# A change to a kernel

A Trainium2 kernel in raw Bass. Each change is traced through the code before it is run; then its result is given, and at the end why.

## The inputs

From the reference program:

~~~python
kernel_name = 'mk_recurrent_d1_jaxref_r8_6d21a3'
_drawn_inputs = setup_inputs
def setup_inputs(seed: int=0):
    np.random.seed(seed)
    _w = jnp.asarray
    def _L0_attn_setup():
        import math
        import jax, jax.numpy as jnp
        import numpy as np
        D_MODEL = 128
        N_HEADS = 16
        D_K = D_MODEL // N_HEADS
        THETA = 10000.0
        def _rope(t, cos, sin):
            B, H, S, d = t.shape
            tp = t.reshape(B, H, S, d // 2, 2)
            even, odd = (tp[..., 0], tp[..., 1])
            r_even = even * cos - odd * sin
            r_odd = even * sin + odd * cos
            return jnp.stack([r_even, r_odd], axis=-1).reshape(B, H, S, d)
        key = jax.random.key(seed)
        k1, k2, k3 = jax.random.split(key, 3)
        B, S = (2, 256)
        x = jax.random.normal(k1, (B, S, D_MODEL), dtype=jnp.float32)
        std_qkv = math.sqrt(2.0 / (D_MODEL + 3 * D_MODEL))
        std_out = math.sqrt(2.0 / (D_MODEL + D_MODEL))
        w_qkv = jnp.clip(jax.random.normal(k2, (3 * D_MODEL, D_MODEL), dtype=jnp.float32) * std_qkv, -3 * std_qkv, 3 * std_qkv)
        b_qkv = jnp.zeros((3 * D_MODEL,), dtype=jnp.float32)
        w_out = jnp.clip(jax.random.normal(k3, (D_MODEL, D_MODEL), dtype=jnp.float32) * std_out, -3 * std_out, 3 * std_out)
        b_out = jnp.zeros((D_MODEL,), dtype=jnp.float32)
        return {'x': x, 'w_qkv': w_qkv, 'b_qkv': b_qkv, 'w_out': w_out, 'b_out': b_out}
    _L0_attn_in = _L0_attn_setup()
    def _L0_ffn_setup():
        import jax, jax.numpy as jnp
        import numpy as np
        EPS = 1e-05
        def _quantize(W):
            gamma = jnp.mean(jnp.abs(W))
            return jnp.clip(jnp.round(W / (gamma + EPS)), -1.0, 1.0)
        key = jax.random.key(seed)
        k_x, k_w1, k_b1, k_w2, k_b2 = jax.random.split(key, 5)
        n_embd = 128
        d_ff = 4 * n_embd
        B, S = (4, 512)
        bound1 = 1.0 / np.sqrt(n_embd)
        bound2 = 1.0 / np.sqrt(d_ff)
        x = jax.random.normal(k_x, (B, S, n_embd), dtype=jnp.float32)
        W1 = jax.random.uniform(k_w1, (d_ff, n_embd), jnp.float32, -bound1, bound1)
        b1 = jax.random.uniform(k_b1, (d_ff,), jnp.float32, -bound1, bound1)
        W2 = jax.random.uniform(k_w2, (n_embd, d_ff), jnp.float32, -bound2, bound2)
        b2 = jax.random.uniform(k_b2, (n_embd,), jnp.float32, -bound2, bound2)
        return {'x': x, 'W1': W1, 'b1': b1, 'W2': W2, 'b2': b2}
    _L0_ffn_in = _L0_ffn_setup()
    _d = {'L0_attn_x': _L0_attn_in['x'], 'L0_attn_w_qkv': _L0_attn_in['w_qkv'], 'L0_attn_b_qkv': _L0_attn_in['b_qkv'], 'L0_attn_w_out': _L0_attn_in['w_out'], 'L0_attn_b_out': _L0_attn_in['b_out'], 'L0_ffn_W1': _L0_ffn_in['W1'], 'L0_ffn_b1': _L0_ffn_in['b1'], 'L0_ffn_W2': _L0_ffn_in['W2'], 'L0_ffn_b2': _L0_ffn_in['b2']}
    _x0 = _d['L0_attn_x']
    _d['L0_attn_x'] = jax.random.normal(jax.random.fold_in(jax.random.key(seed), 1), (16, 256, 128), dtype=_x0.dtype)
    del _x0
    return _d
def setup_inputs(seed=0):
    import zlib
    import numpy as np
    out = dict(_drawn_inputs(seed))
    spreads = {'L0_attn_b_qkv': (0.0, 0.1), 'L0_attn_b_out': (0.0, 0.1)}
    factors = {'L0_ffn_b1': 8.0, 'L0_ffn_b2': 200.0}
    for name, (base, spread) in spreads.items():
        noise = np.random.default_rng([zlib.crc32(name.encode()), seed]).standard_normal(out[name].shape)
        drawn = base * np.exp(spread * noise) if base else spread * noise
        out[name] = jnp.asarray(drawn.astype(out[name].dtype))
    for name, factor in factors.items():
        out[name] = (out[name] * factor).astype(out[name].dtype)
    return out
~~~

## The kernel

This version passes the check below. Parts that the changes do not touch are left out, as marked.

~~~python
from contextlib import ExitStack
import concourse.bass as bass
from concourse import mybir
F32 = mybir.dt.float32
BF16 = mybir.dt.bfloat16
F16 = mybir.dt.float16
ALU = mybir.AluOpType
ACT = mybir.ActivationFunctionType
AX_X = mybir.AxisListType.X
P = 128
DK = 8
QUAD = 32
LN_EPS = 1e-5
Q_EPS = 1e-5
SUM_EPS = 1e-8
MASKED = -1e30
PARTS = 3
ROWS = DK * PARTS * PARTS
SHIFT_ROWS = ROWS + PARTS
AHEAD = 4
STEPS = 12
PASS1 = 16
PASS2 = 33
def attention_ffn_gate(nc, x, w_qkv_t, b_qkv_all, w_out_t, b_out_col, w1_t, w1_rows, b1_cols,
                       w2_t, w2_rows, b2_col, ident_in, mask_in, rope_in, out):
    B, S, D = x.shape
    T = S // P
    H = D // DK
    F = w1_t.shape[1]
    FB = F // P
    G = H // 4
    SCALE = float(DK) ** -0.5
    NT = B * T
    HEADW = DK + 1
    assert T == 2 and D == P and G == 4 and FB == 4 and 3 * G == STEPS
    UNITS = [(g, kb, qb) for g in range(G) for kb, qb in ((0, 0), (0, 1), (1, 1))]
    NU = len(UNITS)
    with ExitStack() as ctx:
        def sb(name, shape, dt=F32):
            return ctx.enter_context(nc.sbuf_tensor(name, shape, dt))
        def sem(name):
            return ctx.enter_context(nc.semaphore(name))
# ... lines 43 to 50 left out
        wout = sb("wout", [P, D])
        bout = sb("bout", [P, 1])
# ... lines 53 to 63 left out
        w2q = sb("w2q", [P, FB, D])
# ... lines 65 to 70 left out
        xnT = sb("xnT", [P, 2, S])
# ... lines 72 to 86 left out
        mT = sb("mT", [PARTS * H, S], BF16)
        probs = sb("probs", [P, NU, 4, P])
        oT = sb("oT", [P, G, S])
        lsum = sb("lsum", [P, T, H])
        linv = sb("linv", [P, T, H])
        onorm = sb("onorm", [P, T, D])
        onT = sb("onT", [P, S])
        hT = sb("hT", [P, FB, S])
        zh = sb("zh", [P, S])
        th = sb("th", [P, S])
        gT = sb("gT", [P, AHEAD, S])
        sg = sb("sg", [P, S])
        res = sb("res", [P, 2, T, D])
        s1 = ctx.enter_context(nc.psum_tensor("s1", [P, 2, 512], F32))
        s2 = ctx.enter_context(nc.psum_tensor("s2", [P, 2, 512], F32))
        pv = ctx.enter_context(nc.psum_tensor("pv", [P, 2, 512], F32))
        misc = ctx.enter_context(nc.psum_tensor("misc", [P, 2, 512], F32))
# ... lines 104 to 108 left out
        shifts_loaded = sem("shifts_loaded")
# ... lines 110 to 122 left out
        xnT_ready = sem("xnT_ready")
        xnT_hi_ready = sem("xnT_hi_ready")
        xnT_lo_ready = sem("xnT_lo_ready")
        qkv_ps = sem("qkv_ps")
        qk_ready = sem("qk_ready")
        v_ready = sem("v_ready")
# ... lines 129 to 137 left out
        partsT_ready = sem("partsT_ready")
        s1_ps = sem("s1_ps")
        max_ready = sem("max_ready")
        shift_step = sem("shift_step")
        mT_ps = sem("mT_ps")
        mT_ready = sem("mT_ready")
# ... lines 144 to 149 left out
        o_ps = sem("o_ps")
        sum_ready = sem("sum_ready")
        onorm_ready = sem("onorm_ready")
        onT_ps = sem("onT_ps")
        onT_ready = sem("onT_ready")
        h_ps = sem("h_ps")
        h_ready = sem("h_ready")
        z_ps = sem("z_ps")
        zh_ready = sem("zh_ready")
        tanh_ready = sem("tanh_ready")
        g_ready = sem("g_ready")
        s_ps = sem("s_ps")
        sg_ready = sem("sg_ready")
        sgT_ps = sem("sgT_ps")
        res_ready = sem("res_ready")
        JOBS = [
            (0, "xnT", [(xnT_ready, 1, 1), (xnT_hi_ready, 1, 1)]),
            (1, "qkv0", [(qk_ready, 2, 1), (v_ready, 2, 1)]),
            (49, "o0", [(onorm_ready, 1, 1)]),
            (49, "o1", [(onorm_ready, 1, 1)]),
            (51, "onT", [(onT_ready, 1, 1)]),
            (3, "qkv1", [(qk_ready, 2, 2), (v_ready, 2, 2)]),
            (52, "proj", [(sg_ready, 1, 1)]),
            (40, "h1", [(h_ready, FB, 4)]),
            (29, "shift", [(mT_ready, 1, 1)]),
            (54, "back", [(res_ready, 1, 1)]),
            (42, "z", [(zh_ready, 1, 1)]),
            (33, "h0", [(h_ready, FB, 2)]),
            (10, "partsq", [(partsT_ready, 2, 1)]),
            (10, "partsk", [(partsT_ready, 2, 2)]),
        ]
        assert all(a[0] % STEPS <= b[0] % STEPS for a, b in zip(JOBS, JOBS[1:]))
        BANK = {name: n % 2 for n, (_, name, _) in enumerate(JOBS)}
        assert (BANK["o0"], BANK["o1"]) == (0, 1)
        NJ = len(JOBS)
        def at_step(table, step, t, known):
            for row in table:
                lag = row[0] // STEPS
                if row[0] % STEPS == step and 0 <= known - lag < B:
                    yield t - lag, known - lag, row
        def iterations(eng, body):
            for t in range(AHEAD):
                body(t, t)
            with eng.Fori(AHEAD, B - AHEAD + 1, AHEAD) as t0:
                for j in range(AHEAD):
                    body(t0 + j, AHEAD + j)
            for t in range(B, B + AHEAD):
                body(t, t)
        FIRST_PASS = [(PASS1 + u, u) for u in range(NU)]
        SECOND_PASS = [(PASS2 + u, u) for u in range(NU)]
        scratch = nc.dram_tensor("scratch", [2, 2, PARTS, D, S], BF16, kind="Internal").ap()
        block = ctx.enter_context(nc.Block())
        @block.sync
        def _(sp):
            half = NT // 2
            xt = x.rearrange("b (i p) d -> p (b i) d", p=P)
            sp.dma_start(xs[:, 0:half, :], xt[:, 0:half, :]).then_inc(x_loaded[0], 16)
            for dst, src in ((ident, ident_in), (mask, mask_in), (rope, rope_in)):
                sp.dma_start(dst[:], src).then_inc(consts_loaded, 16)
            for dst, src in ((wqkv, w_qkv_t), (bqkv, b_qkv_all), (wout, w_out_t), (bout, b_out_col),
                             (w1, w1_t), (w1n, w1_rows), (w2, w2_t), (w2n, w2_rows), (b1, b1_cols),
# ... lines 211 to 213 left out
            sp.wait_ge(stack_ones, 1)
            def spread(b, kb, side):
                sp.wait_ge(partsT_ready, 2 * b + side + 1)
                sp.dma_start(scratch[kb % 2, side].rearrange("c p s -> p c s"), partsT[:, side, :, :]
                             ).then_inc(spread_out[side], 16)
            def stack(b, kb, side):
                sp.wait_ge(spread_out[side], 16 * (b + 1))
                if side == 0:
                    src = scratch[kb % 2, 0].rearrange("c (d h) s -> (c d) (h s)", d=DK)
# ... lines 223 to 226 left out
                for n in range(PARTS):
                    rows = slice(DK * PARTS * n, DK * PARTS * (n + 1))
                    sp.dma_start(kstack[rows, kb % AHEAD, :, :].rearrange("p h s -> p (h s)"),
                                 scratch[kb % 2, 1].rearrange("c (d h) s -> d c (h s)", d=DK)
                                 ).then_inc(stacks_loaded[kb % 2], 16)
            def shift(b, kb):
                sp.wait_ge(mT_ready, b + 1)
                for c in range(PARTS):
                    sp.dma_start(qstack[ROWS + c:ROWS + c + 1, kb % AHEAD, :, :],
                                 mT[H * c:H * (c + 1), :]).then_inc(shifts_loaded, 16)
            def store(b, kb):
                sp.wait_ge(res_ready, b + 1)
                sp.dma_start(out[bass.ds(b, 1), :, :].rearrange("o (i p) d -> p (o i) d", p=P),
                             res[:, kb % 2, :, :]).then_inc(stored[kb % 2], 16)
            WORK = [(29, shift), (55, store), (10, spread, 0), (11, spread, 1), (11, stack, 0), (11, stack, 1)]
            def iteration(t, known):
                for step in range(STEPS):
                    for b, kb, (_, what, *args) in at_step(WORK, step, t, known):
                        what(b, kb, *args)
            iterations(sp, iteration)
            for s in stored:
                sp.wait_ge(s, 16 * B // 2)
        @block.tensor
        def _(pe):
            pe.wait_ge(abs_ready, 3)
            nc.tensor.matmul(misc[:, 0, 0:2], ones[:, :], wabs[:, :], start=True, stop=True).then_inc(gamma_sum, 1)
            pe.wait_ge(weights_ready, 2)
            pe.wait_ge(consts_ready, 2)
            pe.wait_ge(pv_zeroed, 1)
            pe.wait_ge(weights_loaded, 160)
            def job_bank(n, t, known):
                for back in range(2, 4 * NJ, 2):
                    m, it = (n - back) % NJ, (n - back) // NJ
                    lag = JOBS[m][0] // STEPS
                    if 0 <= known + it - lag < B:
                        for s, per, at in JOBS[m][2]:
                            pe.wait_ge(s, per * (t + it - lag) + at)
                        return
            def job(n, t, known, name, b, kb):
                bank = misc[:, BANK[name], :]
                job_bank(n, t, known)
                buf = kb % AHEAD
                if name == "xnT":
                    pe.wait_ge(xn_ready, 2 * b + 2)
                    for i in range(T):
                        mm = nc.tensor.transpose(bank[:, P * i:P * (i + 1)], xn[:, i, :], ident[:, :])
                    mm.then_inc(xnT_ps, 1)
                elif name in ("qkv0", "qkv1"):
                    i = int(name[-1])
                    pe.wait_ge(xnT_ready, b + 1)
                    nc.tensor.matmul(bank[:, 0:3 * D], xnT[:, kb % 2, P * i:P * (i + 1)], wqkv[:, :],
                                     start=True, stop=True).then_inc(qkv_ps, 1)
                elif name in ("partsq", "partsk"):
                    side = name == "partsk"
                    pe.wait_ge(part_lo, b + 1)
                    dst = bank.bitcast(BF16).rearrange("p (c s) -> p c s", s=S)
                    for c in range(PARTS):
                        for i in range(T):
                            mm = nc.tensor.transpose(dst[:, c, P * i:P * (i + 1)], parts[:, c, i, int(side), :],
                                                     ident_bf[:, :])
                    mm.then_inc(partsT_ps, 1)
                elif name == "shift":
                    pe.wait_ge(shift_step, 4 * b + 4)
                    dst = bank.bitcast(BF16)
                    for i in range(T):
                        mm = nc.tensor.transpose(dst[:, P * i:P * (i + 1)],
                                                 mparts[:, i, :, :].rearrange("p c h -> p (c h)"), ident_bf[:, :])
                    mm.then_inc(mT_ps, 1)
                elif name in ("h0", "h1"):
                    pe.wait_ge(xnT_lo_ready, b + 1)
                    pe.wait_ge(xnT_hi_ready, b + 1)
                    for f in range(2):
                        w = w1q[:, P * (2 * int(name[-1]) + f):P * (2 * int(name[-1]) + f + 1)]
                        for k, part in enumerate((xnT_hi, xnT_lo)):
                            mm = nc.tensor.matmul(bank[:, S * f:S * (f + 1)], w, part[:, buf, :],
                                                  start=k == 0, stop=k == 1)
                    mm.then_inc(h_ps, 1)
                elif name == "z":
                    pe.wait_ge(h_ready, FB * b + FB)
                    for f in range(FB // 2):
                        nc.tensor.matmul(bank[:, 0:S], w2q[:, f, :], hT[:, f, :], start=f == 0, stop=False)
                elif name in ("o0", "o1"):
                    i = int(name[-1])
                    pe.wait_ge(oT_ready, G * b + G)
                    for g in range(G):
                        mm = nc.tensor.transpose(bank[:, P * g:P * (g + 1)], oT[:, g, P * i:P * (i + 1)], ident[:, :])
                    mm.then_inc(o_ps, 1)
                elif name == "onT":
                    pe.wait_ge(onorm_ready, b + 1)
                    for i in range(T):
                        mm = nc.tensor.transpose(bank[:, P * i:P * (i + 1)], onorm[:, i, :], ident[:, :])
                    mm.then_inc(onT_ps, 1)
                elif name == "proj":
                    pe.wait_ge(onT_ready, b + 1)
                    nc.tensor.matmul(bank[:, 0:S], wout[:, :], onT[:, :], start=True, stop=True).then_inc(s_ps, 1)
                elif name == "back":
                    pe.wait_ge(sg_ready, b + 1)
                    for i in range(T):
                        mm = nc.tensor.transpose(bank[:, P * i:P * (i + 1)], sg[:, P * i:P * (i + 1)], ident[:, :])
                    mm.then_inc(sgT_ps, 1)
            def z_rest(b, kb):
                for f in range(FB // 2, FB):
                    mm = nc.tensor.matmul(misc[:, BANK["z"], 0:S], w2q[:, f, :], hT[:, f, :], start=False, stop=f == FB - 1)
                mm.then_inc(z_ps, 1)
            def pass1(b, kb, u):
                g, key, query = UNITS[u]
                if u == 0:
                    pe.wait_ge(stacks_loaded[kb % 2], 16 * (1 + PARTS) // 2 * (b - kb % 2) + 16 * (1 + PARTS))
                if kb > 0 or u >= 2:
                    pe.wait_ge(max_ready, NU * b + u - 1)
                bank = s1[:, u % 2, :]
                diagonal = key == query
                if diagonal:
                    nc.tensor.matmul(bank.rearrange("p (h k) -> p h k", h=4), ident_bf[:, :],
                                     mask_bf[:, :].unsqueeze(1).broadcast_to([P, 4, P]), start=True, stop=False)
                for j in range(4):
                    h = 4 * g + j
                    mm = nc.tensor.matmul(bank[:, P * j:P * (j + 1)],
                                          qstack[0:ROWS, kb % AHEAD, h, P * query:P * (query + 1)],
                                          kstack[0:ROWS, kb % AHEAD, h, P * key:P * (key + 1)],
                                          start=not diagonal, stop=not diagonal or j == 3)
                mm.then_inc(s1_ps, 1)
            def pass2(b, kb, u):
                g, key, query = UNITS[u]
                if u == 0:
                    pe.wait_ge(shifts_loaded, 16 * PARTS * (b + 1))
                if kb > 0 or u >= 2:
                    pe.wait_ge(exp_ready, NU * b + u - 1)
                for j in range(4):
                    h = 4 * g + j
                    mm = nc.tensor.matmul(s2[:, u % 2, P * j:P * (j + 1)],
                                          kstack[0:SHIFT_ROWS, kb % AHEAD, h, P * key:P * (key + 1)],
                                          qstack[0:SHIFT_ROWS, kb % AHEAD, h, P * query:P * (query + 1)],
                                          start=True, stop=True)
                mm.then_inc(s2_ps, 1)
            def weigh(b, kb, g):
                pe.wait_ge(causal_ready, 2 * G * b + 2 * g + 2)
                pe.wait_ge(exp_ready, NU * b + 3 * g + 3)
                pe.wait_ge(v_ready, 2 * b + 2)
                if kb > 0 or g >= 2:
                    pe.wait_ge(oT_ready, G * b + g - 1)
                for j in range(4):
                    nc.tensor.matmul(pv[QUAD * j:QUAD * j + HEADW, g % 2, 0:S], vaug[:, kb % AHEAD, 0, 4 * g + j, :],
                                     probs[:, 3 * g:3 * g + 2, j, :], start=True, stop=False)
                for j in range(4):
                    mm = nc.tensor.matmul(pv[QUAD * j:QUAD * j + HEADW, g % 2, P:S], vaug[:, kb % AHEAD, 1, 4 * g + j, :],
                                          probs[:, 3 * g + 2, j, :], start=False, stop=True)
                mm.then_inc(pv_ps, 1)
            WEIGH = [(PASS2 + 3 * g + 5, weigh, g) for g in range(G)] + [(43, z_rest)]
            def iteration(t, known):
                for step in range(STEPS):
                    for b, kb, (_, u) in at_step(FIRST_PASS, step, t, known):
                        pass1(b, kb, u)
                    for b, kb, (_, u) in at_step(SECOND_PASS, step, t, known):
                        pass2(b, kb, u)
                    for b, kb, row in at_step(JOBS, step, t, known):
                        job(JOBS.index(row), t, known, row[1], b, kb)
                    for b, kb, (_, what, *args) in at_step(WEIGH, step, t, known):
                        what(b, kb, *args)
            iterations(pe, iteration)
        @block.vector
        def _(dve):
            dve.memset(ones[:, :], 1.0).then_inc(abs_ready, 1)
            dve.memset(kstack[64:96, :, :, :], 1.0).then_inc(stack_ones, 1)
            dve.memset(vaug[:, :, :, :, DK:HEADW], 1.0).then_inc(v_ones, 1)
            dve.memset(pv[:, :, :], 0.0).then_inc(pv_zeroed, 1)
            dve.memset(mparts[:, :, :, :], 0.0).then_inc(mmax_ready, 1)
            dve.wait_ge(consts_loaded, 48)
            dve.tensor_copy(ident_bf[:, :], ident[:, :]).then_inc(consts_ready, 1)
            dve.tensor_copy(mask_bf[:, :], mask[:, :]).then_inc(consts_ready, 1)
            dve.wait_ge(weights_loaded, 160)
            nc.vector.tensor_reduce(wabs[:, 0:1], w1n[:, :, :], axis=mybir.AxisListType.XY, op=ALU.add,
                                    apply_absolute_value=True).then_inc(abs_ready, 1)
            nc.vector.tensor_reduce(wabs[:, 1:2], w2n[:, :], axis=AX_X, op=ALU.add,
                                    apply_absolute_value=True).then_inc(abs_ready, 1)
            dve.wait_ge(gamma_sum, 1)
            dve.tensor_scalar(gam[:, :], misc[:, 0, 0:2], 1.0 / (F * D), Q_EPS, ALU.mult, ALU.add).then_inc(quant_step, 1)
            dve.wait_ge(quant_step, 1)
            dve.tensor_scalar(thr[:, 0, :], gam[:, :], 0.5, None, ALU.mult).then_inc(quant_step, 1)
            dve.tensor_scalar(thr[:, 1, :], gam[:, :], -0.5, None, ALU.mult).then_inc(quant_step, 1)
            dve.wait_ge(quant_step, 3)
            w2flat = w2[:, :, :].rearrange("p f d -> p (f d)")
            w2qflat = w2q[:, :, :].rearrange("p f d -> p (f d)")
            for n, (w, q) in enumerate(((w1[:, :], w1q[:, :]), (w2flat, w2qflat))):
                dve.tensor_scalar(lowq[:, n, :], w, thr[:, 1, n:n + 1], None, ALU.is_lt).then_inc(quant_step, 1)
                dve.wait_ge(quant_step, 4 + n)
                nc.vector.scalar_tensor_tensor(q, w, thr[:, 0, n:n + 1], lowq[:, n, :], ALU.is_gt,
# ... lines 414 to 427 left out
            def maxima(b, kb, u):
                g, key, query = UNITS[u]
                dve.wait_ge(s1_ps, NU * b + u + 1)
                if u == 0 and kb > 1:
                    dve.wait_ge(shift_step, 4 * (b - 1))
                slot = {(0, 0): 0, (1, 1): 1, (0, 1): 2}[(key, query)]
                nc.vector.tensor_reduce(mx[:, kb % 2, slot, 4 * g:4 * g + 4], s1[:, u % 2, :].rearrange("p (h k) -> p h k", h=4),
                                        axis=AX_X, op=ALU.max).then_inc(max_ready, 1)
            def normalise(b, kb):
                if kb > 0:
                    dve.wait_ge(xnT_ps, b)
                for i in range(T):
                    tile = T * b + i
                    ti = bass.ds(tile, 1)
                    dve.tensor_scalar(xn[:, i:i + 1, :], xs[:, ti, :], mv_of(tile), rstd_of(tile),
                                      ALU.subtract, ALU.mult).then_inc(xn_ready, 1)
            def mv_of(tile):
                return mv[:, bass.ds(tile, 1), 0]
            def rstd_of(tile):
                return rstd[:, bass.ds(tile, 1)]
            def qkv(b, kb, i):
                dve.wait_ge(qkv_ps, 2 * b + i + 1)
                if kb > 0:
                    dve.wait_ge(part_lo, b)
                bank = misc[:, BANK[f"qkv{i}"], :]
                dve.tensor_tensor(qk[:, i, :], bank[:, 0:2 * D], bqkv[:, 0:2 * D], ALU.add).then_inc(qk_ready, 1)
                if kb >= AHEAD:
                    dve.wait_ge(pv_ps, G * (b - AHEAD + 1))
                dve.tensor_tensor(vaug[:, kb % AHEAD, i, :, 0:DK],
                                  bank[:, 2 * D:3 * D].rearrange("p (h d) -> p h d", d=DK),
                                  bqkv[:, 2 * D:3 * D].rearrange("p (h d) -> p h d", d=DK), ALU.add).then_inc(v_ready, 1)
            def partsT_copy(b, kb, side):
                dve.wait_ge(partsT_ps, 2 * b + side + 1)
                if kb > 0:
                    dve.wait_ge(spread_out[side], 16 * b)
                name = ("partsq", "partsk")[side]
                dve.tensor_copy(partsT[:, side, :, :],
                                misc[:, BANK[name], :].bitcast(BF16)[:, 0:PARTS * S].rearrange("p (c s) -> p c s", c=PARTS)
                                ).then_inc(partsT_ready, 1)
            def shift(b, kb):
                dve.wait_ge(max_ready, NU * b + NU)
                if kb > 0:
                    dve.wait_ge(mT_ps, b)
                dve.tensor_tensor(mx[:, kb % 2, 1, :], mx[:, kb % 2, 1, :], mx[:, kb % 2, 2, :], ALU.max).then_inc(mmax_ready, 1)
                dve.wait_ge(mmax_ready, b + 2)
                m = mx[:, kb % 2, 0:2, :]
                dve.tensor_scalar(mparts[:, :, 0, :], m, -1.0, None, ALU.mult).then_inc(shift_step, 1)
                dve.wait_ge(shift_step, 4 * b + 1)
                nc.vector.scalar_tensor_tensor(mrem[:, :, :], m, -1.0, mparts[:, :, 0, :], ALU.mult,
                                               ALU.subtract).then_inc(shift_step, 1)
                dve.wait_ge(shift_step, 4 * b + 2)
                dve.tensor_copy(mparts[:, :, 1, :], mrem[:, :, :]).then_inc(shift_step, 1)
                dve.wait_ge(shift_step, 4 * b + 3)
                dve.tensor_tensor(mparts[:, :, 2, :], mrem[:, :, :], mparts[:, :, 1, :], ALU.subtract).then_inc(shift_step, 1)
            def mT_copy(b, kb):
                dve.wait_ge(mT_ps, b + 1)
                if kb > 0:
                    dve.wait_ge(shifts_loaded, 16 * PARTS * b)
                dve.tensor_copy(mT[:, :], misc[0:PARTS * H, BANK["shift"], :].bitcast(BF16)[:, 0:S]).then_inc(mT_ready, 1)
            def onorm_make(b, kb):
                dve.wait_ge(o_ps, 2 * b + 2)
                heads = misc[:, :, :].rearrange("p i (h w) -> p i h w", w=QUAD)
                if kb > 0:
                    dve.wait_ge(onT_ps, b)
                dve.tensor_scalar(lsum[:, :, :], heads[:, :, :, DK], SUM_EPS, None, ALU.add).then_inc(sum_ready, 1)
                dve.wait_ge(sum_ready, 2 * b + 1)
                nc.vector.reciprocal(linv[:, :, :], lsum[:, :, :]).then_inc(sum_ready, 1)
                dve.wait_ge(sum_ready, 2 * b + 2)
                dve.tensor_tensor(onorm[:, :, :].rearrange("p i (h d) -> p (i h) d", d=DK),
                                  heads[:, :, :, 0:DK].rearrange("p i h d -> p (i h) d"),
                                  linv[:, :, :].rearrange("p i h -> p (i h)").unsqueeze(2).broadcast_to([P, T * H, DK]),
                                  ALU.mult).then_inc(onorm_ready, 1)
            def half_z(b, kb):
                dve.wait_ge(z_ps, b + 1)
                dve.tensor_scalar(zh[:, :], misc[:, BANK["z"], 0:S], b2[:, :], 0.5, ALU.add, ALU.mult).then_inc(zh_ready, 1)
            def silu(b, kb):
                dve.wait_ge(zh_ready, b + 1)
                dve.wait_ge(tanh_ready, b + 1)
                nc.vector.scalar_tensor_tensor(gT[:, kb % AHEAD, :], th[:, :], 1.0, zh[:, :],
                                               ALU.add, ALU.mult).then_inc(g_ready, 1)
            def gate(b, kb):
                dve.wait_ge(s_ps, b + 1)
                if kb > 0:
                    dve.wait_ge(sgT_ps, b)
                nc.vector.scalar_tensor_tensor(sg[:, :], misc[:, BANK["proj"], 0:S], bout[:, :], gT[:, kb % AHEAD, :],
                                               ALU.add, ALU.mult).then_inc(sg_ready, 1)
            def residual(b, kb):
                dve.wait_ge(sgT_ps, b + 1)
                if kb >= 2:
                    dve.wait_ge(stored[kb % 2], 8 * (b - kb % 2))
                dve.tensor_tensor(res[:, kb % 2, :, :], xs[:, bass.ds(T * b, T), :],
                                  misc[:, BANK["back"], 0:S].rearrange("p (i d) -> p i d", i=T), ALU.add).then_inc(res_ready, 1)
            WORK = [
                (0, normalise), (1, qkv, 0), (50, onorm_make), (3, qkv, 1), (53, gate), (28, shift), (29, mT_copy),
                (54, residual), (43, half_z), (44, silu), (10, partsT_copy, 0), (11, partsT_copy, 1),
            ]
            def iteration(t, known):
                for step in range(STEPS):
                    for b, kb, (_, u) in at_step(FIRST_PASS, step, t, known):
                        maxima(b, kb, u)
                    for b, kb, (_, what, *args) in at_step(WORK, step, t, known):
                        what(b, kb, *args)
            iterations(dve, iteration)
        @block.scalar
        def _(act):
            act.wait_ge(stat_step, 2 * NT + 1)
            nc.scalar.activation(std[:, :], mv[:, :, 1], ACT.Sqrt).then_inc(std_ready, 1)
            act.wait_ge(weights_ready, 2)
            def exponentials(b, kb, u):
                g = u // 3
                act.wait_ge(s2_ps, NU * b + u + 1)
                if kb > 0:
                    act.wait_ge(pv_ps, G * (b - 1) + g + 1)
                nc.scalar.activation(probs[:, u, :, :].rearrange("p h q -> p (h q)"), s2[:, u % 2, :], ACT.Exp,
                                     scale=SCALE).then_inc(exp_ready, 1)
            def xnT_copies(b, kb):
                src = misc[:, BANK["xnT"], 0:S]
                act.wait_ge(xnT_ps, b + 1)
                if kb >= 2:
                    act.wait_ge(qkv_ps, 2 * (b - 1))
                    act.wait_ge(xnT_lo_ready, b - 1)
                nc.scalar.copy(xnT[:, kb % 2, :], src).then_inc(xnT_ready, 1)
                if kb >= AHEAD:
                    act.wait_ge(h_ps, 2 * (b - AHEAD + 1))
                nc.scalar.copy(xnT_hi[:, kb % AHEAD, :], src).then_inc(xnT_hi_ready, 1)
            def high(b, kb):
                act.wait_ge(rotated, 2 * b + 2)
                if kb > 0:
                    act.wait_ge(partsT_ps, 2 * b)
                nc.scalar.copy(parts_flat(0), rot_flat).then_inc(part_hi, 1)
            def middle(b, kb):
                act.wait_ge(part_rem, b + 1)
                nc.scalar.copy(parts_flat(1), rem_flat).then_inc(part_mid, 1)
            rot_flat = rot[:, :, :].rearrange("p i n -> p (i n)")
            rem_flat = rem[:, :, :].rearrange("p i n -> p (i n)")
            def parts_flat(c):
                return parts[:, c, :, :, :].rearrange("p i s n -> p (i s n)")
            def hidden(b, kb, half):
                act.wait_ge(h_ps, 2 * b + half + 1)
                if kb > 0 and half == 0:
                    act.wait_ge(z_ps, b)
                for f in range(2):
                    n = 2 * half + f
                    nc.scalar.activation(hT[:, n, :], misc[:, BANK[f"h{half}"], S * f:S * (f + 1)], ACT.Relu,
                                         bias=b1[:, n:n + 1]).then_inc(h_ready, 1)
            def tanh_z(b, kb):
                act.wait_ge(zh_ready, b + 1)
                if kb > 0:
                    act.wait_ge(g_ready, b)
                nc.scalar.activation(th[:, :], zh[:, :], ACT.Tanh).then_inc(tanh_ready, 1)
            def oT_copy(b, kb, g):
                act.wait_ge(pv_ps, G * b + g + 1)
                if kb > 0 and g == 0:
                    act.wait_ge(o_ps, 2 * b)
                nc.scalar.copy(oT[:, g, :], pv[:, g % 2, 0:S]).then_inc(oT_ready, 1)
            def onT_copy(b, kb):
                act.wait_ge(onT_ps, b + 1)
                if kb > 0:
                    act.wait_ge(s_ps, b)
                nc.scalar.copy(onT[:, :], misc[:, BANK["onT"], 0:S]).then_inc(onT_ready, 1)
            WORK = [
                (0, xnT_copies), (51, onT_copy), (33, hidden, 0), (40, hidden, 1), (6, high), (8, middle),
                (43, tanh_z), *((PASS2 + 3 * g + 6, oT_copy, g) for g in range(G)),
            ]
            def iteration(t, known):
                for step in range(STEPS):
                    for b, kb, (_, u) in at_step(SECOND_PASS, step, t, known):
                        exponentials(b, kb, u)
                    for b, kb, (_, what, *args) in at_step(WORK, step, t, known):
                        what(b, kb, *args)
            iterations(act, iteration)
        @block.gpsimd
        def _(pool):
            pool.wait_ge(consts_loaded, 48)
            def low_x(b, kb):
                pool.wait_ge(xnT_ready, b + 1)
                pool.wait_ge(xnT_hi_ready, b + 1)
                if kb >= AHEAD:
                    pool.wait_ge(h_ps, 2 * (b - AHEAD + 1))
                pool.tensor_tensor(xnT_lo[:, kb % AHEAD, :], xnT[:, kb % 2, :], xnT_hi[:, kb % AHEAD, :],
                                   ALU.subtract).then_inc(xnT_lo_ready, 1)
            def rotate(b, kb, i):
                pool.wait_ge(qk_ready, 2 * b + i + 1)
                pair = lambda t, o: t[:, i, :].rearrange("p (n e h) -> p n e h", e=2, h=H)[:, :, o, :]
                table = lambda a, n: rope[:, i, a:a + n].unsqueeze(2).broadcast_to([P, n, H])
# ... lines 613 to 626 left out
            def parts_flat(c):
                return parts[:, c, :, :, :].rearrange("p i s n -> p (i s n)")
            def remainder(b, kb):
                pool.wait_ge(part_hi, b + 1)
                pool.wait_ge(rotated, 2 * b + 2)
                if kb > 0:
                    pool.wait_ge(part_lo, b)
                    pool.wait_ge(part_mid, b)
                pool.tensor_tensor(rem_flat, rot_flat, parts_flat(0), ALU.subtract).then_inc(part_rem, 1)
            def low(b, kb):
                pool.wait_ge(part_mid, b + 1)
                pool.wait_ge(part_rem, b + 1)
                pool.tensor_tensor(parts_flat(2), rem_flat, parts_flat(1), ALU.subtract).then_inc(part_lo, 1)
            def causal(b, kb, u):
                if UNITS[u][1] != UNITS[u][2]:
                    return
                pool.wait_ge(exp_ready, NU * b + u + 1)
                pool.sem_inc(exp_seen, 1)
                nc.gpsimd.affine_select(out=probs[:, u, :, :], in_=probs[:, u, :, :], pattern=[[0, 4], [1, P]],
                                        compare_op=ALU.is_ge, fill=0.0, base=0, channel_multiplier=-1
                                        ).then_inc(causal_ready, 1)
            WORK = [(1, low_x), (2, rotate, 0), (4, rotate, 1), (7, remainder), (8, low)]
            def iteration(t, known):
                for step in range(STEPS):
                    for b, kb, (_, u) in at_step(SECOND_PASS, step, t, known):
                        causal(b, kb, u)
                    for b, kb, (_, what, *args) in at_step(WORK, step, t, known):
                        what(b, kb, *args)
            iterations(pool, iteration)
def kernel(L0_attn_x, L0_attn_w_qkv, L0_attn_b_qkv, L0_attn_w_out, L0_attn_b_out, L0_ffn_W1, L0_ffn_b1,
# ... lines 657 to 661 left out
    B, S, D = x.shape
    F = L0_ffn_W1.shape[0]
# ... lines 664 to 669 left out
    rope = np.concatenate([np.tile(np.repeat(cos, 2, axis=1), (1, 2)), np.tile(-sin, (1, 2)), np.tile(sin, (1, 2))], axis=1)
# ... lines 671 to 688 left out
    args = [nc.dram_tensor(n, a.shape, mybir.dt.from_np(a.dtype), kind="ExternalInput").ap() for n, a in arrays.items()]
    args.append(nc.dram_tensor("y", x.shape, F32, kind="ExternalOutput").ap())
# ... lines 691 to 693 left out
~~~

## The check

Each version is built for the chip and then run in the instruction-level simulator with its race detector on. The run must end, and the outputs must be finite and agree with the reference within bounds. A version can fail by a data race, a semaphore race, a deadlock, NaN or inf, wrong values, a read of memory that it has not written, or a refusal by the build. The simulator fills memory that was never written with NaN and refuses most reads of bytes that still belong to an earlier tile.

## Change 1, to the kernel above

~~~diff
--- before.py
+++ after.py
@@ -19,8 +19,8 @@
 SHIFT_ROWS = ROWS + PARTS
 AHEAD = 4
 STEPS = 12
-PASS1 = 16
-PASS2 = 33
+PASS1 = 18
+PASS2 = 35
 def attention_ffn_gate(nc, x, w_qkv_t, b_qkv_all, w_out_t, b_out_col, w1_t, w1_rows, b1_cols,
                        w2_t, w2_rows, b2_col, ident_in, mask_in, rope_in, out):
     B, S, D = x.shape
@@ -163,25 +163,23 @@
         sgT_ps = sem("sgT_ps")
         res_ready = sem("res_ready")
         JOBS = [
-            (0, "xnT", [(xnT_ready, 1, 1), (xnT_hi_ready, 1, 1)]),
-            (1, "qkv0", [(qk_ready, 2, 1), (v_ready, 2, 1)]),
-            (49, "o0", [(onorm_ready, 1, 1)]),
-            (49, "o1", [(onorm_ready, 1, 1)]),
-            (51, "onT", [(onT_ready, 1, 1)]),
-            (3, "qkv1", [(qk_ready, 2, 2), (v_ready, 2, 2)]),
-            (52, "proj", [(sg_ready, 1, 1)]),
-            (40, "h1", [(h_ready, FB, 4)]),
-            (29, "shift", [(mT_ready, 1, 1)]),
-            (54, "back", [(res_ready, 1, 1)]),
-            (42, "z", [(zh_ready, 1, 1)]),
-            (33, "h0", [(h_ready, FB, 2)]),
-            (10, "partsq", [(partsT_ready, 2, 1)]),
-            (10, "partsk", [(partsT_ready, 2, 2)]),
+            (2, "xnT", [(xnT_ready, 1, 1), (xnT_hi_ready, 1, 1)]),
+            (51, "o1", [(onorm_ready, 2, 1)]),
+            (52, "o0", [(onorm_ready, 2, 2)]),
+            (5, "qkv0", [(qk_ready, 2, 1), (v_ready, 2, 1)]),
+            (6, "qkv1", [(qk_ready, 2, 2), (v_ready, 2, 2)]),
+            (55, "onT", [(onT_ready, 1, 1)]),
+            (31, "shift", [(mT_ready, 1, 1)]),
+            (32, "h1", [(h_ready, FB, 4)]),
+            (57, "proj", [(sg_ready, 1, 1)]),
+            (33, "z", [(zh_ready, 1, 1)]),
+            (22, "h0", [(h_ready, FB, 2)]),
+            (59, "back", [(res_ready, 1, 1)]),
+            (12, "partsq", [(partsT_ready, 2, 1)]),
+            (13, "partsk", [(partsT_ready, 2, 2)]),
         ]
-        assert all(a[0] % STEPS <= b[0] % STEPS for a, b in zip(JOBS, JOBS[1:]))
-        BANK = {name: n % 2 for n, (_, name, _) in enumerate(JOBS)}
+        BANK = {name: own % 2 for own, name, _ in JOBS}
         assert (BANK["o0"], BANK["o1"]) == (0, 1)
-        NJ = len(JOBS)
         def at_step(table, step, t, known):
             for row in table:
                 lag = row[0] // STEPS
@@ -238,7 +236,7 @@
                 sp.wait_ge(res_ready, b + 1)
                 sp.dma_start(out[bass.ds(b, 1), :, :].rearrange("o (i p) d -> p (o i) d", p=P),
                              res[:, kb % 2, :, :]).then_inc(stored[kb % 2], 16)
-            WORK = [(29, shift), (55, store), (10, spread, 0), (11, spread, 1), (11, stack, 0), (11, stack, 1)]
+            WORK = [(31, shift), (59, store), (12, spread, 0), (13, spread, 1), (13, stack, 0), (13, stack, 1)]
             def iteration(t, known):
                 for step in range(STEPS):
                     for b, kb, (_, what, *args) in at_step(WORK, step, t, known):
@@ -254,17 +252,17 @@
             pe.wait_ge(consts_ready, 2)
             pe.wait_ge(pv_zeroed, 1)
             pe.wait_ge(weights_loaded, 160)
-            def job_bank(n, t, known):
-                for back in range(2, 4 * NJ, 2):
-                    m, it = (n - back) % NJ, (n - back) // NJ
-                    lag = JOBS[m][0] // STEPS
-                    if 0 <= known + it - lag < B:
-                        for s, per, at in JOBS[m][2]:
-                            pe.wait_ge(s, per * (t + it - lag) + at)
+            def job_bank(step, t, known):
+                for back in range(2, 4 * STEPS, 2):
+                    then, it = (step - back) % STEPS, (step - back) // STEPS
+                    jobs = list(at_step(JOBS, then, t + it, known + it))
+                    for b, _, (_, _, readers) in jobs:
+                        for s, per, at in readers:
+                            pe.wait_ge(s, per * b + at)
+                    if jobs:
                         return
-            def job(n, t, known, name, b, kb):
+            def job(name, b, kb):
                 bank = misc[:, BANK[name], :]
-                job_bank(n, t, known)
                 buf = kb % AHEAD
                 if name == "xnT":
                     pe.wait_ge(xn_ready, 2 * b + 2)
@@ -289,7 +287,7 @@
                     pe.wait_ge(shift_step, 4 * b + 4)
                     dst = bank.bitcast(BF16)
                     for i in range(T):
-                        mm = nc.tensor.transpose(dst[:, P * i:P * (i + 1)],
+                        mm = nc.tensor.transpose(dst[:, 2 * S + P * i:2 * S + P * (i + 1)],
                                                  mparts[:, i, :, :].rearrange("p c h -> p (c h)"), ident_bf[:, :])
                     mm.then_inc(mT_ps, 1)
                 elif name in ("h0", "h1"):
@@ -303,8 +301,9 @@
                     mm.then_inc(h_ps, 1)
                 elif name == "z":
                     pe.wait_ge(h_ready, FB * b + FB)
-                    for f in range(FB // 2):
-                        nc.tensor.matmul(bank[:, 0:S], w2q[:, f, :], hT[:, f, :], start=f == 0, stop=False)
+                    for f in range(FB):
+                        mm = nc.tensor.matmul(bank[:, 0:S], w2q[:, f, :], hT[:, f, :], start=f == 0, stop=f == FB - 1)
+                    mm.then_inc(z_ps, 1)
                 elif name in ("o0", "o1"):
                     i = int(name[-1])
                     pe.wait_ge(oT_ready, G * b + G)
@@ -312,22 +311,18 @@
                         mm = nc.tensor.transpose(bank[:, P * g:P * (g + 1)], oT[:, g, P * i:P * (i + 1)], ident[:, :])
                     mm.then_inc(o_ps, 1)
                 elif name == "onT":
-                    pe.wait_ge(onorm_ready, b + 1)
+                    pe.wait_ge(onorm_ready, 2 * b + 2)
                     for i in range(T):
                         mm = nc.tensor.transpose(bank[:, P * i:P * (i + 1)], onorm[:, i, :], ident[:, :])
                     mm.then_inc(onT_ps, 1)
                 elif name == "proj":
                     pe.wait_ge(onT_ready, b + 1)
-                    nc.tensor.matmul(bank[:, 0:S], wout[:, :], onT[:, :], start=True, stop=True).then_inc(s_ps, 1)
+                    nc.tensor.matmul(bank[:, S:2 * S], wout[:, :], onT[:, :], start=True, stop=True).then_inc(s_ps, 1)
                 elif name == "back":
                     pe.wait_ge(sg_ready, b + 1)
                     for i in range(T):
                         mm = nc.tensor.transpose(bank[:, P * i:P * (i + 1)], sg[:, P * i:P * (i + 1)], ident[:, :])
                     mm.then_inc(sgT_ps, 1)
-            def z_rest(b, kb):
-                for f in range(FB // 2, FB):
-                    mm = nc.tensor.matmul(misc[:, BANK["z"], 0:S], w2q[:, f, :], hT[:, f, :], start=False, stop=f == FB - 1)
-                mm.then_inc(z_ps, 1)
             def pass1(b, kb, u):
                 g, key, query = UNITS[u]
                 if u == 0:
@@ -372,15 +367,18 @@
                     mm = nc.tensor.matmul(pv[QUAD * j:QUAD * j + HEADW, g % 2, P:S], vaug[:, kb % AHEAD, 1, 4 * g + j, :],
                                           probs[:, 3 * g + 2, j, :], start=False, stop=True)
                 mm.then_inc(pv_ps, 1)
-            WEIGH = [(PASS2 + 3 * g + 5, weigh, g) for g in range(G)] + [(43, z_rest)]
+            WEIGH = [(PASS2 + 3 * g + 5, weigh, g) for g in range(G)]
             def iteration(t, known):
                 for step in range(STEPS):
                     for b, kb, (_, u) in at_step(FIRST_PASS, step, t, known):
                         pass1(b, kb, u)
                     for b, kb, (_, u) in at_step(SECOND_PASS, step, t, known):
                         pass2(b, kb, u)
-                    for b, kb, row in at_step(JOBS, step, t, known):
-                        job(JOBS.index(row), t, known, row[1], b, kb)
+                    jobs = list(at_step(JOBS, step, t, known))
+                    if jobs:
+                        job_bank(step, t, known)
+                    for b, kb, (_, name, _) in jobs:
+                        job(name, b, kb)
                     for b, kb, (_, what, *args) in at_step(WEIGH, step, t, known):
                         what(b, kb, *args)
             iterations(pe, iteration)
@@ -479,24 +477,18 @@
                 dve.tensor_copy(mparts[:, :, 1, :], mrem[:, :, :]).then_inc(shift_step, 1)
                 dve.wait_ge(shift_step, 4 * b + 3)
                 dve.tensor_tensor(mparts[:, :, 2, :], mrem[:, :, :], mparts[:, :, 1, :], ALU.subtract).then_inc(shift_step, 1)
-            def mT_copy(b, kb):
-                dve.wait_ge(mT_ps, b + 1)
-                if kb > 0:
-                    dve.wait_ge(shifts_loaded, 16 * PARTS * b)
-                dve.tensor_copy(mT[:, :], misc[0:PARTS * H, BANK["shift"], :].bitcast(BF16)[:, 0:S]).then_inc(mT_ready, 1)
-            def onorm_make(b, kb):
-                dve.wait_ge(o_ps, 2 * b + 2)
-                heads = misc[:, :, :].rearrange("p i (h w) -> p i h w", w=QUAD)
+            def onorm_make(b, kb, n):
+                i = T - 1 - n
+                dve.wait_ge(o_ps, 2 * b + n + 1)
+                heads = misc[:, BANK[f"o{i}"], :].rearrange("p (h w) -> p h w", w=QUAD)
                 if kb > 0:
                     dve.wait_ge(onT_ps, b)
-                dve.tensor_scalar(lsum[:, :, :], heads[:, :, :, DK], SUM_EPS, None, ALU.add).then_inc(sum_ready, 1)
-                dve.wait_ge(sum_ready, 2 * b + 1)
-                nc.vector.reciprocal(linv[:, :, :], lsum[:, :, :]).then_inc(sum_ready, 1)
-                dve.wait_ge(sum_ready, 2 * b + 2)
-                dve.tensor_tensor(onorm[:, :, :].rearrange("p i (h d) -> p (i h) d", d=DK),
-                                  heads[:, :, :, 0:DK].rearrange("p i h d -> p (i h) d"),
-                                  linv[:, :, :].rearrange("p i h -> p (i h)").unsqueeze(2).broadcast_to([P, T * H, DK]),
-                                  ALU.mult).then_inc(onorm_ready, 1)
+                dve.tensor_scalar(lsum[:, i, :], heads[:, :, DK], SUM_EPS, None, ALU.add).then_inc(sum_ready, 1)
+                dve.wait_ge(sum_ready, 4 * b + 2 * n + 1)
+                nc.vector.reciprocal(linv[:, i, :], lsum[:, i, :]).then_inc(sum_ready, 1)
+                dve.wait_ge(sum_ready, 4 * b + 2 * n + 2)
+                dve.tensor_tensor(onorm[:, i, :].rearrange("p (h d) -> p h d", d=DK), heads[:, :, 0:DK],
+                                  linv[:, i, :].unsqueeze(2).broadcast_to([P, H, DK]), ALU.mult).then_inc(onorm_ready, 1)
             def half_z(b, kb):
                 dve.wait_ge(z_ps, b + 1)
                 dve.tensor_scalar(zh[:, :], misc[:, BANK["z"], 0:S], b2[:, :], 0.5, ALU.add, ALU.mult).then_inc(zh_ready, 1)
@@ -509,7 +501,7 @@
                 dve.wait_ge(s_ps, b + 1)
                 if kb > 0:
                     dve.wait_ge(sgT_ps, b)
-                nc.vector.scalar_tensor_tensor(sg[:, :], misc[:, BANK["proj"], 0:S], bout[:, :], gT[:, kb % AHEAD, :],
+                nc.vector.scalar_tensor_tensor(sg[:, :], misc[:, BANK["proj"], S:2 * S], bout[:, :], gT[:, kb % AHEAD, :],
                                                ALU.add, ALU.mult).then_inc(sg_ready, 1)
             def residual(b, kb):
                 dve.wait_ge(sgT_ps, b + 1)
@@ -518,8 +510,8 @@
                 dve.tensor_tensor(res[:, kb % 2, :, :], xs[:, bass.ds(T * b, T), :],
                                   misc[:, BANK["back"], 0:S].rearrange("p (i d) -> p i d", i=T), ALU.add).then_inc(res_ready, 1)
             WORK = [
-                (0, normalise), (1, qkv, 0), (50, onorm_make), (3, qkv, 1), (53, gate), (28, shift), (29, mT_copy),
-                (54, residual), (43, half_z), (44, silu), (10, partsT_copy, 0), (11, partsT_copy, 1),
+                (51, onorm_make, 0), (52, onorm_make, 1), (5, qkv, 0), (6, qkv, 1), (30, shift), (57, gate), (33, half_z),
+                (35, silu), (59, residual), (0, normalise), (12, partsT_copy, 0), (13, partsT_copy, 1),
             ]
             def iteration(t, known):
                 for step in range(STEPS):
@@ -580,14 +572,19 @@
                 if kb > 0 and g == 0:
                     act.wait_ge(o_ps, 2 * b)
                 nc.scalar.copy(oT[:, g, :], pv[:, g % 2, 0:S]).then_inc(oT_ready, 1)
+            def mT_copy(b, kb):
+                act.wait_ge(mT_ps, b + 1)
+                if kb > 0:
+                    act.wait_ge(shifts_loaded, 16 * PARTS * b)
+                nc.scalar.copy(mT[:, :], misc[0:PARTS * H, BANK["shift"], :].bitcast(BF16)[:, 2 * S:3 * S]).then_inc(mT_ready, 1)
             def onT_copy(b, kb):
                 act.wait_ge(onT_ps, b + 1)
                 if kb > 0:
                     act.wait_ge(s_ps, b)
                 nc.scalar.copy(onT[:, :], misc[:, BANK["onT"], 0:S]).then_inc(onT_ready, 1)
             WORK = [
-                (0, xnT_copies), (51, onT_copy), (33, hidden, 0), (40, hidden, 1), (6, high), (8, middle),
-                (43, tanh_z), *((PASS2 + 3 * g + 6, oT_copy, g) for g in range(G)),
+                (2, xnT_copies), (55, onT_copy), (31, mT_copy), (32, hidden, 1), (9, high), (22, hidden, 0), (10, middle),
+                (34, tanh_z), *((PASS2 + 3 * g + 6, oT_copy, g) for g in range(G)),
             ]
             def iteration(t, known):
                 for step in range(STEPS):
@@ -645,7 +642,7 @@
                 nc.gpsimd.affine_select(out=probs[:, u, :, :], in_=probs[:, u, :, :], pattern=[[0, 4], [1, P]],
                                         compare_op=ALU.is_ge, fill=0.0, base=0, channel_multiplier=-1
                                         ).then_inc(causal_ready, 1)
-            WORK = [(1, low_x), (2, rotate, 0), (4, rotate, 1), (7, remainder), (8, low)]
+            WORK = [(3, low_x), (5, rotate, 0), (6, rotate, 1), (9, remainder), (11, low)]
             def iteration(t, known):
                 for step in range(STEPS):
                     for b, kb, (_, u) in at_step(SECOND_PASS, step, t, known):
~~~

### Trace

1. The hunks, in order.
 - `PASS1` 16→18 and `PASS2` 33→35 move `s1`, `s2`, `pv` and `probs` work.
 - `JOBS` has new own-steps and readers. `onorm_ready` now counts 2 per b. `BANK` becomes `own % 2`, and the ordering assert and `NJ` go.
 - SP `WORK`: shift 31, store 59, spread 12/13, stack 13.
 - `job_bank` looks back by steps and is called once per step.
 - The shift transpose moves to bf16 columns 512..767. `z` is one group and `z_rest` goes. `proj` moves to fp32 columns 256..511.
 - `onT` waits `2 * b + 2`.
 - `onorm_make` is split by bank, with `sum_ready` at 4 per b.
 - `mT_copy` moves from DVE to ACT. `gate` reads `S:2 * S`.
 - The DVE, ACT and Pool `WORK` lists get new steps.

2. Banks. STEPS is 12 (even), so own parity equals step parity. Bank 0: partsq step 0, xnT 2, o0 4, qkv1 6, h1 8, h0 10. Bank 1: partsk 1, o1 3, qkv0 5, onT and shift 7, proj and z 9, back 11. The assert on o0/o1 gives (0, 1). Every operand stays in its 2 KiB bank: shift ends at bf16 768 of 1024, proj at fp32 512.

3. Do the split o jobs count correctly? PE issues o1 at step 3, then o0 at step 4. `dve.wait_ge(o_ps, 2 * b + n + 1)` with `i = T - 1 - n` gives n=0 → i=1 → bank 1, at count 2b+1. For b=0, `sum_ready` goes 1, 2, then 3, 4; the waits 4b+2n+1 and +2 match. For b=15 they are 61, 62, 63, 64. `onorm_ready` reaches 32, and onT waits 2b+2 = 32. No count disagrees.

4. Do the h/z moves break `hT`? h0(b) runs in iteration b+1 at step 10, h1(b) in b+2 at step 8, z(b) in b+2 at step 9, and h0(b+1) in b+2 at step 10. `h_ps` is therefore 2b+1, then 2b+2, in order. `hidden` half 0 of b+1 waits `z_ps` ≥ b+1, which is z(b). That closes the overwrite. Removing `z_rest` only joins its matmuls to z, under the same wait `h_ready` ≥ FB*b+FB.

5. `mT_copy` on ACT keeps `mT_ps` ≥ b+1 and `shifts_loaded` ≥ 48b. It reads bf16 512..767, where the shift job wrote. ScalarE may read PSUM and write SBUF, so the operands are legal.

6. Is there a cycle? PE step 9 waits `onT_ready` and `mT_ready`, both from ACT step 7. Step 11 waits `sg_ready` and `zh_ready` from DVE step 9. Next step 0 waits `part_lo` from Pool step 11, which needs ACT `middle` at step 10. ACT `hidden` 0, ahead of it, needs h0 at PE step 10. Pass2 u=0 at step 11 needs the SP shift from step 7. Every edge points backward in schedule, so no hang shows.

7. Two jobs now share a step and a bank. At step 7 onT writes bank 1 columns 0..255 and increments `onT_ps`; ACT `onT_copy` may then read bank 1. PE goes on to the shift transposes into the same bank after only `pe.wait_ge(shift_step, 4 * b + 4)`. Is the read ordered before that write? `job_bank` ran once, before onT, so it does not wait for `onT_ready`. At step 9 the same holds for DVE `gate` reading proj while PE writes z; z waits only `h_ready`. The bytes are disjoint, but the Trainium skill's PSUM page says TensorE writing while ScalarE or VectorE reads one bank × quadrant at once is a collision, even on disjoint columns. Before the change each job waited for the previous job's readers in its bank. This is an open bank conflict.

8. Does the new lookback find every prior job? In the Fori body `known` is 4..7 on every trip, while t is 4..7, 8..11 and 12..15. Take t=8, known=4, step 1 (partsk, b=7).
 - back=2: `then` = 11, `it` = -1. Row 59 has lag 4, and `0 <= known - lag` becomes 3-4 = -1, so it yields nothing.
 - back=4: `then` = 9. proj, lag 4, is dropped as well; z, lag 2, is yielded with b = 5. PE waits `zh_ready` ≥ 6 and returns.
 
 On the first trip, t=4, no back job had run at iteration 3, so nothing was lost. Before t=8, iteration 7 (known=7) did run back with b=3 at step 11. Its reader is `residual`, with `res_ready` ≥ 4, and that wait is absent.

9. The bytes. back writes bank 1 fp32 0..255, bytes 0..1023, and `residual` reads them on DVE. partsk writes bf16 columns 0..767 of the same bank, bytes 0..1535. The accesses overlap outright.

10. Does another wait close it? Between back at iteration 7 step 11 and partsk at iteration 8 step 1, PE waits for these:
 - Pass1 u=6 and u=7, the latter `max_ready` ≥ NU*b+6. That count is reached when maxima u=5 finishes. Maxima u=5 sits at 18+5=23, step 11, and the DVE `iteration` issues FIRST_PASS before `WORK`, so it precedes `residual`. Maxima u=6 would follow `residual`, but only pass1 u=8 at step 2 needs it.
 - Pass2 u=1 and u=2: `exp_ready` from ACT, which rests on `s2_ps` and `pv_ps`, not on this `residual`.
 - partsq: `h_ready` and `part_lo`, through ACT and Pool. The inputs were `qk_ready` of iteration 7 steps 5 and 6, earlier than `residual`.
 
 None implies `res_ready` ≥ 4. PE can overwrite bank 1 while DVE reads it. The same holds at t=12, b=11.

11. Did the previous schedule have this hole? Its lookback also used `known`, but xnT and qkv0, first in the body, looked back to partsq and partsk with lag 0: 3-0 = 3 is allowed. Placing `back` last with lag 4 opens the hole.

12. Other guards under the new lags. `gate`, `onT_copy` and `onorm_make` skip their `kb > 0` waits at b=4, 8, 12. The PE order of proj after back, onT after proj and o after onT, seen through `s_ps`, `onT_ps` and `o_ps`, still covers them; the skill states matmuls complete in program order. `stack` is partly left out. Its buffers' last readers are earlier PE work, reached through `partsT_ready`. `rotate` is partly left out and only shifts in step.

13. Weighing. Counts, addresses and progress look sound. Two faults of order remain: the missing `res_ready` wait, which leaves overlapping bytes unordered on every run, and the same-bank write/read pairs at steps 7 and 9. The bank pairs can be met earlier, once lag-4 and lag-2 jobs coexist from t=4; both belong to one class. The forecast is a race report on PSUM `misc` bank 1.

Verdict before the run: it fails with a data race (chance of passing: 6 in 100).

### Result

The version failed with a data race.

~~~text
PsumBankConflict: PSUM bank conflict (core 0): PE WRITE(misc) and the earlier Activation READ(misc) both use PSUM bank 7, partitions 0-31, and nothing orders them: the earlier instruction is Activation instruction #60 and engine PE is only synchronized with Activation instructions through #56.
Prior Instruction I-3919 : ACT TensorCopy wait:S[onT_ps]>=R[Activation_tmp_3839] out=[dt.float32@onT_set:[[256, 128], [1, 256]]] in=[dt.float32@misc_set+512:[[1024, 128], [1, 256]]]  update:S[onT_ready]++1
Current Instruction I-956 :  PE Matmult wait:S[shift_step]>=R[PE_tmp_953] out=[dt.bfloat16@misc_set+1536:[[2048, 128], [1, 128]]] in=[dt.bfloat16@ident_bf_set:[[128, 128], [1, 128]], dt.bfloat16@mparts_set:[[256, 128], [1, 128]]] start_tensor_calc=True stop_tensor_calc=True is_transpose=True tile_size=(128, 128) tile_position=(0, 0) 
~~~

## Trying a fix

Step 7 of the trace found this: ACT's `onT_copy` read of fp32 columns 0..255 in PSUM bank 7, `misc` bank 1, is unordered before PE's shift transpose at byte 1536. PE knows Activation only through #56, not #60. Steps 8 to 10 add the absent `res_ready` wait, the same class.

~~~diff
--- before.py
+++ after.py
@@ -278,4 +278,6 @@
                     side = name == "partsk"
                     pe.wait_ge(part_lo, b + 1)
+                    if name == "partsk" and kb >= AHEAD - 1:
+                        pe.wait_ge(res_ready, b - AHEAD + 1)
                     dst = bank.bitcast(BF16).rearrange("p (c s) -> p c s", s=S)
                     for c in range(PARTS):
@@ -378,6 +380,9 @@
                     if jobs:
                         job_bank(step, t, known)
-                    for b, kb, (_, name, _) in jobs:
+                    for n, (b, kb, (_, name, readers)) in enumerate(jobs):
                         job(name, b, kb)
+                        if n + 1 < len(jobs):
+                            for s, per, at in readers:
+                                pe.wait_ge(s, per * b + at)
                     for b, kb, (_, what, *args) in at_step(WEIGH, step, t, known):
                         what(b, kb, *args)
~~~

Shift now waits for `onT_ready` and z for `sg_ready`; `onT_copy` precedes `mT_copy` on ACT and `gate` precedes `half_z` on DVE, so neither wait closes a cycle. At b=3 the new `res_ready` wait is for 0; at b=7 and b=11 it is for 4 and 8, past `residual` of the previous iteration. The schedule and shared columns stay. The left-out rotate and stack lines leave some risk of a hidden race, but most printed counts hold. Chance of passing: 85 in 100.

The patched version passed the check.

The run confirms that the two patched places together pass; neither hunk was run alone, so the need for the `res_ready` wait rests on the code, and the patched version was not run on a chip. The text before the run says "at byte 1536", but the message's `misc_set+1536` counts bf16 elements: the transpose starts at bf16 column 512, byte 1024, of `misc` bank 1. The patch cures the fault. It keeps the new steps and the shared banks with their disjoint columns, but gives up the overlap of the shift transposes with `onT_copy` and of z with `gate`.

## Why change 1 failed

The deciding rule is in the Trainium skill's PSUM page: TensorE writing while ScalarE reads one bank × quadrant collides, disjoint columns included. Before the change, `job` called `job_bank(n, t, known)` for each job, so the readers of the previous job in that bank were waited for.

On a chip, an overlap in time raises `PSUM_COLLISION`, and the read mostly returns wrong data. That is harm (not run).

The trace in hindsight. The forecast was right. Step 7 decided it, with the exact pair and the missing `onT_ready` wait.

Step 12 is false: "skip their `kb > 0` waits at b=4, 8, 12". These lag-4 readers have kb=0 at t=4, 8, 12, so b=0, 4, 8. b=12 runs at t=16 with kb=12 and keeps its waits.

The first result settles step 7's onT/shift pair. The proj/z pair and the missing `res_ready` wait of steps 8 to 10 follow from the code, but no run reported either. The patched version orders both: z waits for `sg_ready`, and partsk waits for `res_ready` of 0, 4 and 8 at t=4, 8 and 12.

Steps 6 and 12 lean partly on left-out lines.

To carry over. When a schedule change puts two TensorE jobs one after the other into one PSUM bank × quadrant, check that the first job's reader cannot run while the second job writes, even on disjoint columns. When a loop body is built with a stand-in index, check that its lookback still finds jobs of the previous trip.
